# A change to a kernel

A Trainium2 kernel in raw Bass. Each change is traced through the code before it is run; then its result is given, and at the end why.

## The inputs

The reference program's inputs, by name, type and shape:

~~~text
L0_attn_X: float32 [1, 1024, 256]
L0_attn_Wq: float32 [256, 256]
L0_attn_Wk: float32 [256, 64]
L0_attn_Wv: float32 [256, 64]
L0_attn_Wo: float32 [256, 256]
L0_ffn_gate_weight: float32 [16, 256]
L0_ffn_expert_bias: float32 [16]
L0_ffn_gate_proj: float32 [16, 128, 256]
L0_ffn_up_proj: float32 [16, 128, 256]
L0_ffn_down_proj: float32 [16, 256, 128]
L0_ffn_shared_gate: float32 [128, 256]
L0_ffn_shared_up: float32 [128, 256]
L0_ffn_shared_down: float32 [256, 128]
L0_c: float32 [1, 256]
L0_wmod: float32 [256, 1536]
L1_attn_Wq: bfloat16 [4, 256, 256]
L1_attn_bq: bfloat16 [4, 256]
L1_attn_Wk: bfloat16 [4, 256, 256]
L1_attn_bk: bfloat16 [4, 256]
L1_attn_Wv: bfloat16 [4, 256, 256]
L1_attn_bv: bfloat16 [4, 256]
L1_attn_Wo: bfloat16 [4, 256, 256]
L1_attn_bo: bfloat16 [4, 256]
L1_ffn_gate_w: float32 [64, 256]
L1_ffn_gate_bias: float32 [64]
L1_ffn_w1: float32 [64, 64, 256]
L1_ffn_w2: float32 [64, 256, 64]
L1_ffn_shared_up: float32 [256, 256]
L1_ffn_shared_down: float32 [256, 256]
L1_c: float32 [1, 256]
L1_wmod: float32 [256, 1536]
~~~

## The kernel

This version passes the check below. Parts that the changes do not touch are left out, as marked.

~~~python
import concourse.bass as bass
from concourse import mybir
from concourse.alu_op_type import AluOpType as ALU
from contextlib import ExitStack
import numpy as np
F32 = mybir.dt.float32
F32R = mybir.dt.float32r
BF16 = mybir.dt.bfloat16
ACT = mybir.ActivationFunctionType
AX = mybir.AxisListType
P = 128
T = 1024
D = 256
NJ = T // P
NC = D // P
HALF = 512
NH = T // HALF
BANKS = 8
EPS = 1e-5
HEADS, KV_HEADS, DH = 32, 8, 8
GQ = HEADS // KV_HEADS
# ... lines 22 to 27 left out
LAYERS = 4
class Order:
    def __init__(self, eng, sem):
        self.eng, self.sem, self.done, self.peak = eng, sem, 0, 0
    def mark(self, ins):
        ins.then_inc(self.sem, 1)
        self.done = self.done + 1
        return ins
    def settle(self):
        self.eng.wait_ge(self.sem, self.done)
    def link(self, ins):
        self.mark(ins)
        self.settle()
class Chip:
    def __init__(self, nc, ctx):
        self.nc, self.ctx = nc, ctx
        self.ps = ctx.enter_context(nc.psum_tensor("ps", [P, BANKS, HALF], F32))
        self.xT = self.sb("xT", [P, NC, T])
        self.h_hi = self.sb("h_hi", [P, NC, T], F32R)
        self.h_lo = self.sb("h_lo", [P, NC, T], F32R)
        self.ident = self.sb("ident", [P, P])
        self.mods = [self.sb(f"mod{i}", [P, 12]) for i in range(2)]
        self.norm_sems = [self.sem("ln_" + s) for s in ("tok", "var", "sd", "rstd", "xna", "xnd", "back", "hi", "ord")]
        self.norms = 0
        self.warm, self.warmed = self.sb("warm", [P, 16]), 0
    def sb(self, name, shape, dt=F32, ctx=None):
        return (ctx or self.ctx).enter_context(self.nc.sbuf_tensor(name, shape, dt))
    def sem(self, name):
        return self.ctx.enter_context(self.nc.semaphore(name))
    def warm_up(self, function):
        self.nc.scalar.activation(self.warm[:, self.warmed:self.warmed + 1], self.ident[:, 0:1], function)
        self.warmed += 1
def mod_col(chip, layer, which, c):
    return chip.mods[layer][:, which * NC + c:which * NC + c + 1]
class Modulation:
    loaded = False
    def __init__(self, nc, chip, ctx, layer, c_cols, wmod):
        n = f"mo{layer}_"
        self.nc, self.chip, self.mod, self.c_cols, self.wmod = nc, chip, chip.mods[layer], c_cols, wmod
        self.w = chip.sb(n + "w", [P, NC, 6 * D], ctx=ctx)
        self.c_in = chip.sb(n + "c", [P, NC], ctx=ctx)
        self.c_act = chip.sb(n + "ca", [P, NC], ctx=ctx)
        self.tmp = chip.sb(n + "t", [P, 3, 2, NC], ctx=ctx)
        self.w_in, self.c_done, self.act_done, self.mm_done, self.ready, self.order_sem = (
            chip.sem(n + s) for s in ("w_in", "c_in", "act", "mm", "ready", "ord"))
# ... lines 73 to 88 left out
    def columns(self, dve, bank):
        nc, tmp = self.nc, self.tmp
        order = Order(dve, self.order_sem)
# ... lines 92 to 96 left out
        order.mark(nc.vector.tensor_scalar(scales, scales, 1.0, None, ALU.add))
        order.mark(nc.vector.tensor_scalar(sign, gates, 0.0, None, ALU.is_ge))
        order.link(nc.vector.tensor_scalar(minus, gates, -1.0, None, ALU.mult))
        order.mark(nc.vector.tensor_scalar(sign, sign, 2.0, -1.0, ALU.mult, ALU.add))
        order.link(nc.vector.tensor_tensor(size, gates, minus, ALU.max))
        order.link(nc.vector.tensor_scalar(size, size, 0.25, None, ALU.max))
        nc.vector.tensor_tensor(gates, sign, size, ALU.mult).then_inc(self.ready, 1)
        dve.wait_ge(self.ready, 1)
def first_load(nc, chip, x, ident, others):
    with ExitStack() as ctx:
        xt = chip.sb("x_tok", [P, NJ, D], ctx=ctx)
        x_in = [chip.sem(f"fl_x{i}") for i in range(NH)]
        id_in, turned = (chip.sem("fl_" + s) for s in ("id", "turned"))
# ... lines 110 to 122 left out
            for half in range(NH):
                pe.wait_ge(x_in[half], 16)
                for c in range(NC):
                    for q in range(4):
                        last = nc.tensor.transpose(chip.ps[:, half * NC + c, q * P:(q + 1) * P],
                                                   xt[:, half * 4 + q, c * P:(c + 1) * P], chip.ident[:])
                    last.then_inc(turned, 1)
        @block.vector
        def _(dve):
            for half in range(NH):
                for c in range(NC):
                    dve.wait_ge(turned, half * NC + c + 1)
                    nc.vector.tensor_copy(chip.xT[:, c, half * HALF:(half + 1) * HALF],
                                          chip.ps[:, half * NC + c, :])
def norm(nc, chip, tag, layer, shift, scale, beside, mod=None):
# ... lines 138 to 144 stand in the diff
        rstd = chip.sb(n + "rs", [P, NJ], ctx=ctx)
        nmr = chip.sb(n + "nm", [P, NJ], ctx=ctx)
        tok_ready, var_ready, sd_ready, rstd_ready, xn_act, xn_dve, back_ready, hi_ready, order_sem = chip.norm_sems
        k = chip.norms
        chip.norms += 1
        block = ctx.enter_context(nc.Block())
        @block.sync
        def _(sp):
            for weights in beside:
                if not weights.loaded:
                    weights.load(sp)
        @block.gpsimd
        def _(pool):
            for weights in beside:
                weights.split(pool)
        @block.tensor
        def _(pe):
            for j in range(NJ):
                for c in range(NC):
                    last = nc.tensor.transpose(chip.ps[:, j // 2, (j % 2) * D + c * P:(j % 2) * D + (c + 1) * P],
                                               chip.xT[:, c, j * P:(j + 1) * P], chip.ident[:])
                if j % 2:
                    last.then_inc(tok_ready, 1)
            if mod:
                mod.products(pe, BANKS - 1)
            for j in range(NJ):
                if mod and j == 4:
                    pe.wait_ge(mod.ready, 1)
                if j % 4 == 0:
                    pe.wait_ge(xn_act, 4 * k + j // 2 + 2)
                    pe.wait_ge(xn_dve, 4 * k + j // 2 + 2)
                for c in range(NC):
                    last = nc.tensor.transpose(chip.ps[:, 4 + (j // 4) * NC + c, (j % 4) * P:(j % 4 + 1) * P],
                                               xn[:, j, c * P:(c + 1) * P], chip.ident[:])
                if j % 4 == 3:
                    last.then_inc(back_ready, 1)
# ... lines 181 to 187 stand in the diff
                order.mark(nc.vector.bn_stats(st[:, j, :], chip.ps[:, j // 2, (j % 2) * D:(j % 2 + 1) * D]))
            order.settle()
            for j in range(NJ):
                last = order.mark(nc.vector.bn_aggr(mv[:, j, :], st[:, j, :]))
            order.settle()
            nc.vector.tensor_scalar(var[:], mv[:, :, 1], EPS, None, ALU.add).then_inc(var_ready, 1)
            dve.wait_ge(sd_ready, k + 1)
            order.link(nc.vector.reciprocal(r0[:], sd[:]))
            order.link(nc.vector.tensor_tensor(r1[:], r0[:], r0[:], ALU.mult))
            order.link(nc.vector.tensor_tensor(r1[:], r1[:], var[:], ALU.mult))
            order.link(nc.vector.tensor_scalar(r1[:], r1[:], -0.5, 1.5, ALU.mult, ALU.add))
            order.link(nc.vector.tensor_tensor(rstd[:], r0[:], r1[:], ALU.mult))
            nc.vector.scalar_tensor_tensor(nmr[:], mv[:, :, 0], -1.0, rstd[:], ALU.mult, ALU.mult)\
                .then_inc(rstd_ready, 1)
            for j in (2, 3, 6, 7):
                nc.vector.tensor_scalar(xn[:, j, :], chip.ps[:, j // 2, (j % 2) * D:(j % 2 + 1) * D],
                                        mv[:, j, 0:1], rstd[:, j:j + 1], ALU.subtract, ALU.mult)\
                    .then_inc(xn_dve, 1)
            if mod:
                mod.columns(dve, BANKS - 1)
# ... lines 208 to 218 stand in the diff
            if mod:
                mod.activate(act)
            chip.warm_up(ACT.Sqrt)
            act.wait_ge(var_ready, k + 1)
            nc.scalar.activation(sd[:], var[:], ACT.Sqrt).then_inc(sd_ready, 1)
            act.wait_ge(rstd_ready, k + 1)
            for j in (0, 1, 4, 5):
                nc.scalar.activation(xn[:, j, :], chip.ps[:, j // 2, (j % 2) * D:(j % 2 + 1) * D], ACT.Identity,
                                     bias=nmr[:, j:j + 1], scale=rstd[:, j:j + 1]).then_inc(xn_act, 1)
            if mod:
                act.wait_ge(mod.ready, 1)
# ... lines 230 to 238 stand in the diff
    for k in chunks:
        for w, m in ((w_hi, m_hi), (w_hi, m_lo), (w_lo, m_hi)):
            last = nc.tensor.matmul(pe_out, w(k), m(k), start=(i == 0), stop=(i == n - 1))
            i += 1
    return last
class Attention0Weights:
    loaded = True
    def __init__(self, nc, chip, ctx, wq, wk, wv, rep_q, rep_k, lanes):
        self.nc = nc
        self.sources = (wq, 0, D), (wk, D, D + 64), (wv, D + 64, D + 128)
        self.constants = rep_q, rep_k, lanes
        self.raw = chip.sb("ap_w", [P, NC, D + 2 * 64], ctx=ctx)
        self.wd = [chip.sb(f"ap_wd{i}", [P, NC, 5, 2, 64], F32R, ctx) for i in range(2)]
        self.wv = [chip.sb(f"ap_wv{i}", [P, NC, 64], F32R, ctx) for i in range(2)]
        self.rk = chip.sb("ap_rk", [P, KV_HEADS, P], ctx=ctx)
# ... lines 254 to 256 left out
        self.w_in, self.c_in, self.w_split, self.r_ready, self.order_sem = (
            chip.sem("ap_" + s) for s in ("w", "c", "split", "r", "sord"))
# ... lines 259 to 265 left out
    def split(self, pool, repq_r, id_r, ident):
        nc, order = self.nc, Order(pool, self.order_sem)
# ... lines 268 to 271 left out
        for k in range(NC):
            order.mark(nc.gpsimd.tensor_copy(self.wd[0][:, k], wide[k]))
        order.link(nc.gpsimd.tensor_copy(self.wv[0][:], v))
        for k in range(NC):
            order.mark(nc.gpsimd.tensor_tensor(self.wd[1][:, k], wide[k], self.wd[0][:, k].bitcast(F32),
                                               ALU.subtract))
        order.settle()
# ... lines 279 to 282 left out
        order.mark(nc.gpsimd.tensor_copy(self.rk_r[:], self.rk[:]))
        order.mark(nc.gpsimd.tensor_copy(id_r[:], ident[:]))
        order.settle()
        nc.gpsimd.tensor_copy(repq_r[:], self.rq[:]).then_inc(self.r_ready, 1)
class Attention0:
    loaded = True
    def __init__(self, nc, chip, ctx, weights_ctx, wq, wk, wv, wo, rep_q, rep_k, lanes):
        self.nc, self.chip, self.wo = nc, chip, wo
# ... lines 291 to 298 left out
        self.wo_in, self.zeroed = chip.sem("a_wo_in"), chip.sem("a_zeroed")
# ... lines 300 to 305 left out
def attention0_project(nc, chip, att):
    with ExitStack() as ctx:
        weights, qT, krep, vall = att.weights, att.qT, att.krep, att.vall
        wd, wvp, rk_r, lane = weights.wd, weights.wv, weights.rk_r, weights.lane
        hi = chip.sb("ap_hi", [P, 2, HALF], F32R, ctx)
        mm, hi_done, freed, rep_mm, v_mm, rep_a, rep_d, zeroed = (
            chip.sem("ap_" + s) for s in ("mm", "hi", "free", "rmm", "vmm", "ra", "rd", "z"))
# ... lines 313 to 323 left out
        def _(dve):
            for n, (t, half) in enumerate(JOBS):
                dve.wait_ge(hi_done, n + 1)
                nc.vector.scalar_tensor_tensor(qT[:, t, half * HALF:(half + 1) * HALF],
                                               hi[:, n % 2, :].bitcast(F32), lane[:, 0:1], chip.ps[:, n % 2, :],
                                               ALU.mult, ALU.add).then_inc(freed, 1)
# ... lines 330 to 333 left out
            for n in range(1, 2 * KV_HEADS, 2):
                dve.wait_ge(rep_mm, n + 1)
                nc.vector.tensor_scalar(krep[:, n // 2, HALF:T], chip.ps[:, 4 + n % 4, :], lane[:, 1:2], None,
                                        ALU.add).then_inc(rep_d, 1)
        @block.scalar
        def _(act):
            for n, (t, half) in enumerate(JOBS):
# ... lines 341 to 343 left out
                nc.scalar.activation(hi[:, n % 2, :], chip.ps[:, n % 2, :], ACT.Copy).then_inc(hi_done, 1)
            for n in range(0, 2 * KV_HEADS, 2):
                act.wait_ge(rep_mm, n + 1)
                nc.scalar.activation(krep[:, n // 2, 0:HALF], chip.ps[:, 4 + n % 4, :], ACT.Identity,
                                     bias=lane[:, 1:2]).then_inc(rep_a, 1)
        @block.tensor
        def _(pe):
            pe.wait_ge(weights.w_split, 1)
            for n, (t, half) in enumerate(JOBS):
                cols = slice(half * HALF, (half + 1) * HALF)
                if n >= 2:
                    pe.wait_ge(freed, n - 1)
                three_parts(chip.ps[:, n % 2, :], nc,
                            lambda k: wd[0][:, k, t, :, :], lambda k: wd[1][:, k, t, :, :],
                            lambda k: chip.h_hi[:, k, cols], lambda k: chip.h_lo[:, k, cols],
                            range(NC)).then_inc(mm, 1)
            for j in range(NJ):
                cols = slice(j * P, (j + 1) * P)
                last = three_parts(chip.ps[:, 2, j * 64:(j + 1) * 64], nc,
                                   lambda k: chip.h_hi[:, k, cols], lambda k: chip.h_lo[:, k, cols],
# ... lines 364 to 366 left out
            for n in range(2 * KV_HEADS):
                if n >= 4:
                    pe.wait_ge(rep_d if n % 2 else rep_a, (n - 4) // 2 + 1)
                nc.tensor.matmul(chip.ps[:, 4 + n % 4, :], rk_r[:, n // 2, :],
                                 qT[:, 4, (n % 2) * HALF:(n % 2 + 1) * HALF], start=True, stop=True)\
                    .then_inc(rep_mm, 1)
def attention0_core(nc, chip, att):
    ps = chip.ps
# ... lines 375 to 379 left out
    SLOTS = 4
    SCALE = float(DH) ** -0.5
    LASTG = KV_HEADS - 1
    with ExitStack() as ctx:
# ... lines 384 to 387 left out
        probs = chip.sb("ac_p", [P, SLOTS, GQ, HALF], ctx=ctx)
        ot = chip.sb("ac_ot", [P, 2, HALF], ctx=ctx)
# ... lines 390 to 393 left out
        names = ("score_mm", "exp_done", "pv_mm", "o_out", "o_turned", "o_done", "max_mm", "max_done", "m_ready",
                 "qa_mm", "qa_done", "qb_mm", "qb_done", "kk_done", "vg_done", "zeroed", "ord")
        (score_mm, exp_done, pv_mm, o_out, o_turned, o_done, max_mm, max_done, m_ready,
         qa_mm, qa_done, qb_mm, qb_done, kk_done, vg_done, zeroed, order_sem) = (
            chip.sem("ac_" + s) for s in names)
# ... lines 399 to 423 left out
        def _(pe):
            def max_block(slot, n):
                h, j, half = block_of(n)
                nc.tensor.matmul(ps[:, MAXB + n % 2, :], qa[slot][:, j * P:(j + 1) * P],
                                 kk[slot][:, h, half * HALF:(half + 1) * HALF], start=True, stop=True)\
                    .then_inc(max_mm, 1)
            def spread_q(pair, par, half):
                nc.tensor.matmul(ps[:, TRB, :], repq_r[:, par, :], qT[:, pair, half * HALF:(half + 1) * HALF],
                                 start=True, stop=True).then_inc(qa_mm, 1)
            def spread_q_max(pair, par, half):
                for q in range(4):
                    cols = slice(half * HALF + q * P, half * HALF + (q + 1) * P)
                    nc.tensor.matmul(ps[:, TRB, q * P:(q + 1) * P], repq_r[:, par, :], qT[:, pair, cols],
# ... lines 437 to 446 left out
            def values(g, par, s, part):
# ... lines 448 to 455 left out
                cols = slice(part * (HALF // 2), (part + 1) * (HALF // 2))
                for h in range(GQ):
                    last = nc.tensor.matmul(ps[h * QUAD:(h + 1) * QUAD, PVB, cols], vg[par][:, s % NJ, :],
                                            probs[:, s % SLOTS, h, cols], start=(s % NJ == 0 and part == 0),
# ... lines 460 to 481 left out
            def body(g, par, pair1, pair2):
# ... lines 483 to 492 left out
                for step in range(STEPS):
# ... lines 494 to 500 left out
                    for pair in range(2):
                        if step or not is_first(g):
                            pe.wait_ge(exp_done, g * (2 * STEPS) + (2 * step + pair - 1))
                        for h in (2 * pair, 2 * pair + 1):
                            last = nc.tensor.matmul(ps[:, h, :], kk[par][:, h, kt * P:(kt + 1) * P],
                                                    qb[par][:, qh * HALF:(qh + 1) * HALF], start=True, stop=True)
# ... lines 507 to 545 left out
        def _(act):
            def keep_q(dst, sem, done, value, half):
                act.wait_ge(sem, value)
                nc.scalar.activation(dst[:, half * HALF:(half + 1) * HALF], ps[:, TRB, :], ACT.Copy)\
                    .then_inc(done, 1)
# ... lines 551 to 556 left out
            def values_out(g, qh):
# ... lines 558 to 562 left out
                nc.scalar.activation(ot[:, qh, :], ps[:, PVB, :], ACT.Copy).then_inc(o_out, 1)
            def body(g, par, pair1, pair2):
                nxt = 1 - par
                for step in range(STEPS):
                    for pair in range(2):
                        act.wait_ge(score_mm, g * (2 * STEPS) + (2 * step + pair + 1))
                        if pair == 0 and (step >= SLOTS or not is_first(g)):
                            act.wait_ge(pv_mm, g * STEPS + (step - SLOTS + 1))
                        nc.scalar.activation(probs[:, step % SLOTS, 2 * pair:2 * pair + 2, :],
                                             ps[:, 2 * pair:2 * pair + 2, :], ACT.Exp, scale=SCALE)\
# ... lines 573 to 586 left out
        def _(dve):
            order = Order(dve, order_sem)
# ... lines 589 to 602 left out
            def outputs(g, qh):
                dve.wait_ge(o_turned, g * NH + (qh + 1))
                turned = ps[:, TRB, :].rearrange("p (q h r) -> p q h r", q=4, h=GQ)
                order.link(nc.vector.reciprocal(rinv[:], turned[:, :, :, DH]))
                cols = out[:, qh * 4:(qh + 1) * 4, bass.ds(g * (GQ * DH), GQ * DH)]
                nc.vector.tensor_tensor(cols.rearrange("p q (h d) -> p q h d", h=GQ), turned[:, :, :, 0:DH],
                                        rinv[:].unsqueeze(3).to_broadcast([P, 4, GQ, DH]), ALU.mult)\
# ... lines 610 to 618 left out
            base = order.done
            MARKS = 2 * 2 + 2
            def body(g, par, pair1, pair2):
                order.done = base if is_first(g) else g * MARKS + (base - 3)
# ... lines 623 to 660 left out
def attention0_output(nc, chip, att):
    with ExitStack() as ctx:
# ... lines 663 to 665 left out
        w_split, turned, hi_done, lo_done, mm, order_sem = (
            chip.sem("ao_" + s) for s in ("ws", "turned", "hi", "lo", "mm", "ord"))
        block = ctx.enter_context(nc.Block())
        @block.vector
        def _(dve):
            order = Order(dve, order_sem)
# ... lines 672 to 674 left out
            for i in range(NH * NC):
                half, c = i // NC, i % NC
                cols = slice(half * HALF, (half + 1) * HALF)
                dve.wait_ge(hi_done, i + 1)
                nc.vector.tensor_tensor(chip.h_lo[:, c, cols], chip.ps[:, i, :], chip.h_hi[:, c, cols].bitcast(F32),
                                        ALU.subtract).then_inc(lo_done, 1)
            for i in range(NH * NC):
                half, c = i // NC, i % NC
                cols = slice(half * HALF, (half + 1) * HALF)
                dve.wait_ge(mm, i + 1)
                nc.vector.scalar_tensor_tensor(chip.xT[:, c, cols], chip.ps[:, 4 + i, :], mod_col(chip, 0, 2, c),
                                               chip.xT[:, c, cols], ALU.mult, ALU.add)
        @block.scalar
        def _(act):
            for i in range(NH * NC):
                half, c = i // NC, i % NC
                act.wait_ge(turned, i + 1)
                nc.scalar.activation(chip.h_hi[:, c, half * HALF:(half + 1) * HALF], chip.ps[:, i, :], ACT.Copy)\
                    .then_inc(hi_done, 1)
        @block.tensor
        def _(pe):
# ... lines 696 to 702 left out
            for i in range(NH * NC):
                half, c = i // NC, i % NC
                cols = slice(half * HALF, (half + 1) * HALF)
                pe.wait_ge(lo_done, (half + 1) * NC)
                three_parts(chip.ps[:, 4 + i, :], nc,
                            lambda k: w_hi[:, k, c * P:(c + 1) * P], lambda k: w_lo[:, k, c * P:(c + 1) * P],
                            lambda k: chip.h_hi[:, k, cols], lambda k: chip.h_lo[:, k, cols],
                            range(NC)).then_inc(mm, 1)
class Router:
    loaded = False
    BANK = 6
    def __init__(self, nc, chip, ctx, tag, gate_w, gate_b, tri, n_experts, n_groups, top_groups, top_k, scaling):
        self.nc, self.chip, self.sources, E, G = nc, chip, (gate_w, gate_b, tri), n_experts, n_groups
# ... lines 716 to 718 left out
        sb = lambda name, shape, dt=F32: chip.sb(n + name, shape, dt, ctx)
        self.raw, self.hi, self.lo = sb("w", [P, NC, E]), sb("wh", [P, NC, E], F32R), sb("wl", [P, NC, E], F32R)
        self.bias, self.tri = sb("b", [P, E]), sb("tri", [P, G, G])
# ... lines 722 to 730 left out
        (self.w_in, self.b_in, self.w_split, self.split_order, self.logit_mm, self.sig_done, self.score_turned,
         self.kept, self.cw_ready, self.turned, self.ready, self.order_sem) = (
            chip.sem(n + s) for s in ("w", "b", "ws", "so", "lg", "sg", "st", "kp", "cwr", "tu", "rdy", "ord"))
    def load(self, sp):
# ... lines 735 to 737 left out
        sp.dma_start(self.bias[:], gate_b.rearrange("(a e) -> a e", a=1).to_broadcast([P, E])).then_inc(self.b_in, 16)
        sp.dma_start(self.tri[:], tri[:, 0:G, 0:G]).then_inc(self.b_in, 16)
    def split(self, pool):
        order = Order(pool, self.split_order)
        pool.wait_ge(self.w_in, 16)
        order.link(self.nc.gpsimd.tensor_copy(self.hi[:], self.raw[:]))
        self.nc.gpsimd.tensor_tensor(self.lo[:], self.raw[:], self.hi[:].bitcast(F32), ALU.subtract)\
            .then_inc(self.w_split, 1)
    def logits(self, pe):
        chip, E = self.chip, self.E
        pe.wait_ge(self.w_split, 1)
        for half in range(NH):
            cols = slice(half * HALF, (half + 1) * HALF)
            three_parts(chip.ps[0:E, self.BANK + half, :], self.nc,
                        lambda k: self.hi[:, k, :], lambda k: self.lo[:, k, :],
                        lambda k: chip.h_hi[:, k, cols], lambda k: chip.h_lo[:, k, cols],
# ... lines 754 to 768 left out
    def scores(self, act):
        for half in range(NH):
            act.wait_ge(self.logit_mm, half + 1)
            self.nc.scalar.activation(self.scoreT[:, half * HALF:(half + 1) * HALF],
                                      self.chip.ps[0:self.E, self.BANK + half, :], ACT.Sigmoid)\
                .then_inc(self.sig_done, 1)
    def choose(self, dve, between):
# ... lines 776 to 778 left out
        score, biased, bias, tri_t, gsum, gmask, gfill, cmp_a, cmp_b, masked, replaced, best, wsum, winv, cw = (
            self.score, self.biased, self.bias, self.tri, self.gsum, self.gmask, self.gfill, self.cmp_a, self.cmp_b,
            self.masked, self.replaced, self.best, self.wsum, self.winv, self.cw)
        order = Order(dve, self.order_sem)
        tt, ts = nc.vector.tensor_tensor, nc.vector.tensor_scalar
        order.mark(nc.vector.memset(cw[:].bitcast(mybir.dt.uint32), 0))
# ... lines 785 to 787 left out
        order.link(tt(biased[:], turned, bias[:].unsqueeze(1).to_broadcast([P, NJ, E]), ALU.add))
# ... lines 789 to 791 left out
        order.mark(tt(top[0][0][:], a0, a1, ALU.max))
        order.link(tt(top[0][1][:], a0, a1, ALU.min))
        for lv in range(1, len(top)):
            hi, lo = top[lv - 1][0], top[lv - 1][1]
            order.mark(tt(top[lv][2][:], hi[:, :, 0::2], hi[:, :, 1::2], ALU.min))
            order.mark(tt(top[lv][3][:], lo[:, :, 0::2], lo[:, :, 1::2], ALU.max))
            order.link(tt(top[lv][0][:], hi[:, :, 0::2], hi[:, :, 1::2], ALU.max))
            order.link(tt(top[lv][1][:], top[lv][2][:], top[lv][3][:], ALU.max))
        between()
        order.link(tt(gsum[:].rearrange("p j g -> p (j g)"), top[-1][0][:, :, 0], top[-1][1][:, :, 0], ALU.add))
# ... lines 802 to 804 left out
        order.mark(tt(cmp_a[:], other, own, ALU.is_gt))
        order.link(tt(cmp_b[:], other, own, ALU.is_ge))
        order.link(tt(cmp_b[:], cmp_b[:], tri_t[:].unsqueeze(1).to_broadcast([P, NJ, G, G]), ALU.mult))
        between()
        order.link(tt(cmp_a[:], cmp_a[:], cmp_b[:], ALU.max))
        order.link(nc.vector.tensor_reduce(gmask[:], cmp_a[:], AX.X, ALU.add))
        order.link(ts(gmask[:], gmask[:], float(top_groups), None, ALU.is_lt))
        between()
        order.link(ts(gfill[:], gmask[:], BIG, -BIG, ALU.mult, ALU.add))
        m4 = masked[:].rearrange("p j (g e) -> p (j g) e", g=G)
        wide = [P, JG, ES]
        order.link(tt(m4, b, gmask[:].rearrange("p j g -> p (j g)").unsqueeze(2).to_broadcast(wide), ALU.mult))
        order.link(tt(m4, m4, gfill[:].rearrange("p j g -> p (j g)").unsqueeze(2).to_broadcast(wide), ALU.add))
        between()
        for j in range(NJ):
            order.mark(nc.vector.max(best[:, j, :], masked[:, j, :]))
        order.settle()
        between()
        order.link(nc.vector.memset(best[:, :, top_k:8], -BIG))
        for j in range(NJ):
            order.mark(nc.vector.match_replace(replaced[:, j, :], best[:, j, :], masked[:, j, :], -BIG))
        order.settle()
# ... lines 827 to 829 left out
        order.link(tt(masked[:], masked[:], score[:], ALU.mult))
        order.link(nc.vector.tensor_reduce(wsum[:], masked[:], AX.X, ALU.add))
        order.link(ts(wsum[:], wsum[:], 1e-20, None, ALU.add))
        order.link(nc.vector.reciprocal(winv[:], wsum[:]))
        order.link(ts(winv[:], winv[:], scaling, None, ALU.mult))
        between()
        order.link(tt(masked[:], masked[:], winv[:].unsqueeze(2).to_broadcast([P, NJ, E]), ALU.mult))
# ... lines 837 to 839 left out
    def keep(self, dve):
        for half in range(NH):
            dve.wait_ge(self.turned, half + 1)
            self.nc.vector.tensor_copy(self.cwT[:, half * HALF:(half + 1) * HALF],
                                       self.chip.ps[:, self.BANK + half, :]).then_inc(self.ready, 1)
class Experts:
    loaded = False
    SLOTS = 3
    def __init__(self, nc, chip, ctx, tag, source, gated, n_plain, e2):
# ... lines 849 to 854 left out
        self.raw = [chip.sb(f"{n}raw{i}", [P, wall], ctx=ctx) for i in range(self.SLOTS)]
        self.w_hi = [chip.sb(f"{n}wh{i}", [P, wall], F32R, ctx) for i in range(self.SLOTS)]
        self.w_lo = [chip.sb(f"{n}wl{i}", [P, wall], F32R, ctx) for i in range(self.SLOTS)]
        self.pick = [chip.sb(f"{n}pk{i}", [P, P], F32R, ctx) for i in range(self.SLOTS)]
        self.e2_t = chip.sb(n + "e2", [P, 64], ctx=ctx)
        self.zero = chip.sb(n + "zero", [P, 1], ctx=ctx)
        self.w_in = [chip.sem(f"{n}win{i}") for i in range(self.SLOTS)]
        self.e2_in, self.w_split, self.down_mm, self.order_sem = (chip.sem(n + s) for s in ("e2", "ws", "dm", "po"))
        self.loops = (self.n_units - self.SLOTS) // self.SLOTS
    def first_units(self, body):
        for e in range(self.SLOTS):
            body(e, e, 0, e < self.n_plain)
    def later_units(self, eng, body):
        with eng.Fori(0, self.loops) as i:
            for u in range(self.SLOTS):
                body(i * self.SLOTS + (self.SLOTS + u), u, i + 1, False)
        for e in range(self.SLOTS * (self.loops + 1), self.n_units):
            body(e, e % self.SLOTS, e // self.SLOTS, False)
# ... lines 873 to 875 left out
    def load_unit(self, sp, e, slot, before):
        if not (isinstance(before, int) and before == 0):
            sp.wait_ge(self.w_split, e - (self.SLOTS - 1))
        sp.dma_start(self.raw[slot][:], self.source[e]).then_inc(self.w_in[slot], 16)
    def split_unit(self, pool, order, e, slot, before, plain):
        nc, n_plain = self.nc, self.n_plain
        raw, w_hi, w_lo, pick = self.raw[slot], self.w_hi[slot], self.w_lo[slot], self.pick[slot]
        order.done = e + 1 if plain else e * 2 + (1 - n_plain) if n_plain <= 1 else e * 2 - (n_plain - 1)
        if not (isinstance(before, int) and before == 0):
            pool.wait_ge(self.down_mm, e * 2 - (2 * self.SLOTS - 2))
        pool.wait_ge(self.w_in[slot], before * 16 + 16)
        def keep(dst, src, zeros):
            order.link(nc.gpsimd.tensor_tensor(dst, src, zeros, ALU.add))
# ... lines 889 to 900 left out
    def split(self, pool):
        order = Order(pool, self.order_sem)
# ... lines 903 to 905 left out
def experts(nc, chip, tag, exp, layer, router, mod=None):
    NP, cwT = exp.n_plain, router.cwT
    gated, n_units, UPS, WUP, WSLOTS, units = exp.gated, exp.n_units, exp.ups, exp.wup, exp.SLOTS, exp.units
    w_hi, w_lo, pick, w_split, down_mm = exp.w_hi, exp.w_lo, exp.pick, exp.w_split, exp.down_mm
    n = f"e{tag}_"
    with ExitStack() as ctx:
        a = chip.sb(n + "a", [P, 2, HALF], ctx=ctx)
        t = chip.sb(n + "t", [P, 2, HALF], ctx=ctx)
        hf = chip.sb(n + "hf", [P, 2, HALF], ctx=ctx)
        hh = chip.sb(n + "hh", [P, 2, HALF], F32R, ctx)
        hl = chip.sb(n + "hl", [P, 2, HALF], F32R, ctx)
        first_mm, up_mm, pick_mm, a_done, t_done, hf_done, hh_done, hl_done = (
            chip.sem(n + s) for s in ("fm", "um", "bm", "a", "t", "hf", "hh", "hl"))
# ... lines 919 to 925 left out
        def _(pool):
            for u in range(2 * NP):
# ... lines 928 to 930 left out
                nc.gpsimd.tensor_tensor(hl[:, u % 2, :], hf[:, u % 2, :], hh[:, u % 2, :].bitcast(F32), ALU.subtract)\
                    .then_inc(hl_done, 1)
            order = Order(pool, exp.order_sem)
# ... lines 934 to 940 left out
        def _(pe):
            def up(e, par, half, plain):
                cols = slice(half * HALF, (half + 1) * HALF)
                u = e * 2 + half
                now = not first(e)
                for m in range(UPS):
# ... lines 947 to 952 left out
                    three_parts(chip.ps[:, bank, :], nc,
                                lambda k: w_hi[par][:, (m * NC + k) * P:(m * NC + k + 1) * P],
                                lambda k: w_lo[par][:, (m * NC + k) * P:(m * NC + k + 1) * P],
                                lambda k: chip.h_hi[:, k, cols], lambda k: chip.h_lo[:, k, cols],
# ... lines 957 to 963 left out
                if not plain:
# ... lines 965 to 970 left out
                    nc.tensor.matmul(chip.ps[:, pick_bank(half), :], pick[par][:], cwT[:, cols],
# ... lines 972 to 993 left out
        def _(act):
            def body(e, par, before, plain):
                for half in range(2):
# ... lines 997 to 1003 left out
                    if plain:
# ... lines 1005 to 1007 left out
                        nc.scalar.activation(hf[:, half, :], (t if gated else a)[:, half, :],
                                             ACT.Copy if gated else ACT.Square).then_inc(hf_done, 1)
# ... lines 1010 to 1012 left out
                    nc.scalar.activation(hh[:, half, :], hf[:, half, :], ACT.Copy).then_inc(hh_done, 1)
# ... lines 1014 to 1021 left out
        def _(dve):
            def times_up(u, half):
                dve.wait_ge(a_done, u + 1)
                dve.wait_ge(up_mm, u + 1)
                nc.vector.tensor_tensor(t[:, half, :], a[:, half, :], chip.ps[:, 5, :], ALU.mult).then_inc(t_done, 1)
            def inner(e, half):
# ... lines 1028 to 1034 left out
                else:
                    dve.wait_ge(a_done, u + 1)
                    dve.wait_ge(pick_mm, u - (2 * NP - 1))
                    nc.vector.tensor_tensor(t[:, half, :], a[:, half, :], chip.ps[:, 6 + half, :], ALU.mult)\
# ... lines 1039 to 1041 left out
                nc.vector.tensor_tensor(hf[:, half, :], other[:, half, :], picked, ALU.mult).then_inc(hf_done, 1)
            def low(e, half):
# ... lines 1044 to 1046 left out
                nc.vector.tensor_tensor(hl[:, half, :], hf[:, half, :], hh[:, half, :].bitcast(F32), ALU.subtract)\
# ... lines 1048 to 1065 left out
            for half in range(NH):
                dve.wait_ge(down_mm, 2 * n_units - 1 + half)
                for c in range(NC):
                    cols = slice(half * HALF, (half + 1) * HALF)
                    nc.vector.scalar_tensor_tensor(chip.xT[:, c, cols], chip.ps[:, c * NH + half, :],
                                                   mod_col(chip, layer, 5, c), chip.xT[:, c, cols], ALU.mult, ALU.add)
class Attention1Weights:
    loaded = False
    SCALE = float(D) ** -0.5
    def __init__(self, nc, chip, ctx, matrices, biases):
# ... lines 1076 to 1079 left out
        self.w_in, self.wo_in, self.b_in, self.w_ready, self.order_sem = (
            chip.sem("b_" + s) for s in ("win", "woin", "bin", "wok", "sord"))
# ... lines 1082 to 1092 left out
    def split(self, pool):
        pool.wait_ge(self.w_in, 48)
        for m in (1, 0, 2):
            if m == 0:
                op = self.nc.gpsimd.tensor_scalar(self.w[:, m], self.raw[:, m], self.SCALE, None, ALU.mult)
# ... lines 1098 to 1100 left out
def attention1(nc, chip, weights):
    ps = chip.ps
# ... lines 1103 to 1107 left out
    SLOTS = 3
    with ExitStack() as ctx:
# ... lines 1110 to 1117 left out
        nm = chip.sb("b_nm", [P, SLOTS], ctx=ctx)
        rs = chip.sb("b_rs", [P, SLOTS], ctx=ctx)
        ri = chip.sb("b_ri", [P, SLOTS], ctx=ctx)
        pr = chip.sb("b_p", [P, SLOTS, T], ctx=ctx)
# ... lines 1122 to 1126 left out
        names = ("wook", "bok", "pj", "pjh", "pjl", "vm", "vh", "vl", "sm", "mx", "ex",
                 "nr", "tm", "th", "tl", "om", "oh", "ol", "fm", "fh", "fl", "ord")
        (wo_ready, b_ready, pj_mm, pj_hi, pj_lo, v_mm, v_his, v_los, s_mm, s_max, s_exp,
         s_norm, t_mm, t_hi, t_lo, o_mm, o_hi, o_lo, f_mm, f_hi, f_lo, osem) = (
            chip.sem("b_" + s) for s in names)
        block = ctx.enter_context(nc.Block())
        def halfcols(half):
            return slice(half * HALF, (half + 1) * HALF)
# ... lines 1135 to 1149 left out
        def _(pe):
# ... lines 1151 to 1155 left out
            def project(blocks):
                for n, m, c, half, bank in blocks:
                    wc = [w[:, m, k, c * P:(c + 1) * P] for k in range(NC)]
                    two_parts(ps[:, bank, :], [wc[0], wc[0], wc[1], wc[1]],
                              [x[:, k, halfcols(half)] for k in range(NC) for x in (chip.h_hi, chip.h_lo)])\
                        .then_inc(pj_mm, 1)
            def project_v(half):
                for bank in range(2):
                    for u in range(2):
                        rows = slice((half * 4 + bank * 2 + u) * P, (half * 4 + bank * 2 + u + 1) * P)
                        last = two_parts(ps[:, T_BANK + bank, u * D:(u + 1) * D],
                                         [x[:, k, rows] for k in range(NC) for x in (chip.h_hi, chip.h_lo)],
                                         [w[:, 2, 0, :], w[:, 2, 0, :], w[:, 2, 1, :], w[:, 2, 1, :]])
                    last.then_inc(v_mm, 1)
            def layer(i, last_layer):
# ... lines 1171 to 1184 left out
                def turn(j):
# ... lines 1186 to 1190 left out
                    for kt in range(NJ):
                        last = nc.tensor.transpose(ps[:, T_BANK + kt // 4, (kt % 4) * P:(kt % 4 + 1) * P],
                                                   pr[:, j % SLOTS, kt * P:(kt + 1) * P], chip.ident[:])
# ... lines 1194 to 1246 left out
            with pe.Fori(0, LAST) as i:
                layer(i, False)
            layer(LAST, True)
        @block.scalar
        def _(act):
            def take_weights(m, scale, sem):
                nc.scalar.activation(w[:, m], w_raw[:, m], ACT.Copy, scale=scale).then_inc(sem, 1)
            def keep(blocks, i):
                for n, m, c, half, bank in blocks:
                    act.wait_ge(pj_mm, i * PJ + (n + 1))
                    nc.scalar.activation(qk_hi[:, m, c, halfcols(half)], ps[:, bank, :], ACT.Identity,
                                         bias=b[:, m, c:c + 1]).then_inc(pj_hi, 1)
            def keep_v(half, i):
                for bank in range(2):
                    act.wait_ge(v_mm, i * VB + (half * 2 + bank + 1))
                    j = half * 4 + bank * 2
                    nc.scalar.activation(v_hi[:, j:j + 2, :], ps[:, T_BANK + bank, :].rearrange("p (j d) -> p j d", j=2),
                                         ACT.Copy).then_inc(v_his, 1)
            def layer(i, last_layer):
                def exps(j):
                    act.wait_ge(s_max, i * NJ + (j + 1))
                    if j >= SLOTS:
                        act.wait_ge(t_mm, i * NJ + (j - SLOTS + 1))
                    u = j % SLOTS
                    nc.scalar.activation(pr[:, u, :], ps[:, score_banks(j), :], ACT.Exp,
                                         bias=nm[:, u:u + 1], accum_out=rs[:, u:u + 1]).then_inc(s_exp, 1)
                def keep_turned(j):
                    act.wait_ge(t_mm, i * NJ + (j + 1))
                    nc.scalar.activation(pt_hi[:, :, j * P:(j + 1) * P],
                                         ps[:, T_BANK:T_BANK + 2, :].rearrange("p b (k q) -> p (b k) q", q=P),
                                         ACT.Copy).then_inc(t_hi, 1)
                def keep_values(half, c):
                    if half + c == 0:
                        act.wait_ge(b_ready, i * 2 + 2)
                    act.wait_ge(o_mm, i * OB + (half * NC + c + 1))
                    nc.scalar.activation(a_hi[:, c, halfcols(half)], ps[:, O_BANK + c, :], ACT.Identity,
                                         bias=b[:, 2, c:c + 1]).then_inc(o_hi, 1)
                def keep_h(half):
                    for c in range(NC):
                        act.wait_ge(f_mm, i * OB + (half * NC + c + 1))
                        nc.scalar.activation(chip.h_hi[:, c, halfcols(half)], ps[:, SECOND + c, :], ACT.Identity,
                                             bias=b[:, 3, c:c + 1]).then_inc(f_hi, 1)
                keep(K_SECOND, i)
# ... lines 1290 to 1298 stand in the diff
                    if j in (3, 4, 5) and not last_layer:
                        act.wait_ge(v_mm, i * VB + VB)
                        act.wait_ge(w_in, i * 48 + 96)
                        take_weights(j - 3, SCALE if j == 3 else 1.0, w_ready)
                    if j >= NJ - 2:
                        keep_values(0, j - (NJ - 2))
                keep_turned(NJ - 2)
                if not last_layer:
                    keep_h(0)
                keep_turned(NJ - 1)
                if not last_layer:
                    act.wait_ge(b_ready, i * 2 + 3)
                    keep(K_FIRST, i + 1)
                keep_values(1, 0)
                keep_values(1, 1)
                if not last_layer:
# ... lines 1315 to 1322 left out
            with act.Fori(0, LAST) as i:
                layer(i, False)
            layer(LAST, True)
        @block.vector
        def _(dve):
            order = Order(dve, osem)
            MARKS = NJ
            def low(dst, psum, bias, hi, sem):
                nc.vector.scalar_tensor_tensor(dst, psum, bias, hi.bitcast(F32), ALU.add, ALU.subtract)\
                    .then_inc(sem, 1)
# ... lines 1333 to 1335 left out
                    low(qk_lo[:, m, c, halfcols(half)], ps[:, bank, :], b[:, m, c:c + 1],
                        qk_hi[:, m, c, halfcols(half)], pj_lo)
            def keep_v(half, i):
                for bank in range(2):
                    dve.wait_ge(v_his, i * VB + (half * 2 + bank + 1))
                    j = half * 4 + bank * 2
                    nc.vector.tensor_tensor(v_lo[:, j:j + 2, :], ps[:, T_BANK + bank, :].rearrange("p (j d) -> p j d", j=2),
                                            v_hi[:, j:j + 2, :].bitcast(F32), ALU.subtract).then_inc(v_los, 1)
            def take_biases(m, i):
                nc.vector.tensor_copy(b[:, m:m + 2, :], b_all[:, m:m + 2, i, :]).then_inc(b_ready, 1)
                dve.wait_ge(b_ready, i * 2 + (1 if m == 0 else 2))
            def layer(i, last_layer):
                order.done = i * MARKS + base
                def maxima(j):
                    dve.wait_ge(s_mm, i * NJ + (j + 1))
# ... lines 1351 to 1360 stand in the diff
                    dve.wait_ge(t_hi, i * NJ + (j + 1))
                    cols = slice(j * P, (j + 1) * P)
                    nc.vector.tensor_tensor(pt_lo[:, :, cols],
                                            ps[:, T_BANK:T_BANK + 2, :].rearrange("p b (k q) -> p (b k) q", q=P),
                                            pt_hi[:, :, cols].bitcast(F32), ALU.subtract).then_inc(t_lo, 1)
                def low_values(half, c):
                    dve.wait_ge(o_hi, i * OB + (half * NC + c + 1))
                    low(a_lo[:, c, halfcols(half)], ps[:, O_BANK + c, :], b[:, 2, c:c + 1],
                        a_hi[:, c, halfcols(half)], o_lo)
                def low_h(half):
                    for c in range(NC):
                        dve.wait_ge(f_hi, i * OB + (half * NC + c + 1))
                        low(chip.h_lo[:, c, halfcols(half)], ps[:, SECOND + c, :], b[:, 3, c:c + 1],
                            chip.h_hi[:, c, halfcols(half)], f_lo)
                def residual(half):
                    for c in range(NC):
                        dve.wait_ge(f_mm, i * OB + (half * NC + c + 1))
                        nc.vector.scalar_tensor_tensor(chip.xT[:, c, halfcols(half)], ps[:, SECOND + c, :],
                                                       mod_col(chip, 1, 2, c), chip.xT[:, c, halfcols(half)],
                                                       ALU.mult, ALU.add).then_inc(f_lo, 1)
                keep(K_SECOND, i)
                keep(Q_SECOND, i)
                take_biases(2, i)
                if not last_layer:
                    take_biases(0, i + 1)
# ... lines 1386 to 1397 stand in the diff
                    for c in range(NC):
                        order.mark(nc.vector.tensor_scalar(chip.xT[:, c, :], chip.xT[:, c, :], gb[:, c:c + 1], None,
                                                           ALU.add))
                    order.settle()
                low_values(0, 1)
                low_turned(NJ - 2)
                if last_layer:
                    residual(0)
                else:
                    low_h(0)
                low_turned(NJ - 1)
                if not last_layer:
                    keep(K_FIRST, i + 1)
                low_values(1, 0)
                low_values(1, 1)
# ... lines 1413 to 1421 left out
            order.mark(nc.vector.tensor_scalar(b_all[:, 0], b_raw[:, 0], SCALE, None, ALU.mult))
# ... lines 1423 to 1427 left out
            base = order.done
            with dve.Fori(0, LAST) as i:
                layer(i, False)
            layer(LAST, True)
def store(nc, chip, out):
    with ExitStack() as ctx:
        o = chip.sb("s_o", [P, NJ, D], ctx=ctx)
        turned, kept, stored = (chip.sem("s_" + s) for s in ("turned", "kept", "stored"))
        block = ctx.enter_context(nc.Block())
        dst = out.rearrange("a (j p) d -> p (a j) d", p=P)
# ... lines 1438 to 1452 left out
        def _(sp):
            for b in range(2):
                sp.wait_ge(kept, 2 * b + 2)
                sp.dma_start(dst[:, 4 * b:4 * b + 4, :], o[:, 4 * b:4 * b + 4, :]).then_inc(stored, 16)
# ... lines 1457 to 1461 left out
        chip = Chip(nc, ctx)
# ... lines 1463 to 1518 left out
def kernel(**inputs):
# ... lines 1520 to 1522 left out
    cols = lambda v: v.reshape(NC, P).T
    bias = lambda v: v.reshape(LAYERS, NC, P).transpose(0, 2, 1)
    args = {
        "x": a["L0_attn_X"], "c0": cols(a["L0_c"]), "wmod0": a["L0_wmod"],
# ... lines 1527 to 1530 left out
        "c1": cols(a["L1_c"]), "wmod1": a["L1_wmod"],
        "wq1": a["L1_attn_Wq"], "bq1": bias(a["L1_attn_bq"]), "wk1": a["L1_attn_Wk"], "bk1": bias(a["L1_attn_bk"]),
        "wv1": a["L1_attn_Wv"], "bv1": bias(a["L1_attn_bv"]), "wo1": a["L1_attn_Wo"], "bo1": bias(a["L1_attn_bo"]),
# ... lines 1534 to 1545 left out
~~~

## The check

Each version is built for the chip and then run in the instruction-level simulator with its race detector on. The run must end, and the outputs must be finite and agree with the reference within bounds. A version can fail by a data race, a semaphore race, a deadlock, NaN or inf, wrong values, a read of memory that it has not written, or a refusal by the build. The simulator fills memory that was never written with NaN and refuses most reads of bytes that still belong to an earlier tile. The race detector takes semaphore waits and drains, with what follows from them, as order. Queue order serves between TensorE's matmuls and transposes, except in the row-tile case below; on another engine it does not order a compute instruction's write after an earlier compute instruction's read, whatever the distance. It also counts as data races, when nothing orders them, two engines on one PSUM bank and 32-partition quadrant, reads included; two matmuls from different row tiles of one tiling mode into one bank and quadrant; and two Pool instructions in which different Q7 cores both read or both write the same 16 partitions, the cores being counted from each operand's start partition. A wait on an engine's compute instruction covers its earlier compute instructions. Most reads of SBUF or PSUM bytes last written under another tensor's name are refused, padding included.

## Change 1, to the kernel above

~~~diff
--- before.py
+++ after.py
@@ -138,7 +138,7 @@
     n = f"ln{tag}_"
     with ExitStack() as ctx:
         xn = chip.sb(n + "xn", [P, NJ, D], ctx=ctx)
-        hf = chip.sb(n + "hf", [P, 2, HALF], ctx=ctx)
+        hf = chip.sb(n + "hf", [P, NH * NC, HALF], ctx=ctx)
         st = chip.sb(n + "st", [P, NJ, 6], ctx=ctx)
         mv = chip.sb(n + "mv", [P, NJ, 2], ctx=ctx)
         var, sd, r0, r1 = (chip.sb(n + s, [P, NJ], ctx=ctx) for s in ("var", "sd", "r0", "r1"))
@@ -181,7 +181,7 @@
         @block.vector
         def _(dve):
             order = Order(dve, order_sem)
-            order.done = k * (2 * NJ + 5 + NH * NC)
+            order.done = k * (2 * NJ + 5 + NH * NC // 2)
             for j in range(NJ):
                 if j % 2 == 0:
                     dve.wait_ge(tok_ready, 4 * k + j // 2 + 1)
@@ -208,11 +208,13 @@
             for i in range(NH * NC):
                 half, c = i // NC, i % NC
                 cols = slice(half * HALF, (half + 1) * HALF)
-                dve.wait_ge(hi_ready, 4 * k + i + 1)
-                order.link(nc.vector.tensor_scalar(hf[:, i % 2, :], chip.ps[:, 4 + i, :],
-                                                   mod_col(chip, layer, scale, c), mod_col(chip, layer, shift, c),
-                                                   ALU.mult, ALU.add))
-                nc.vector.tensor_tensor(chip.h_lo[:, c, cols], hf[:, i % 2, :],
+                if i % 2:
+                    dve.wait_ge(back_ready, 2 * k + half + 1)
+                    order.link(nc.vector.tensor_scalar(hf[:, i, :], chip.ps[:, 4 + i, :],
+                                                       mod_col(chip, layer, scale, c), mod_col(chip, layer, shift, c),
+                                                       ALU.mult, ALU.add))
+                dve.wait_ge(hi_ready, 6 * k + (2, 3, 5, 6)[i])
+                nc.vector.tensor_tensor(chip.h_lo[:, c, cols], hf[:, i, :],
                                         chip.h_hi[:, c, cols].bitcast(F32), ALU.subtract)
         @block.scalar
         def _(act):
@@ -230,9 +232,10 @@
             for i in range(NH * NC):
                 half, c = i // NC, i % NC
                 act.wait_ge(back_ready, 2 * k + half + 1)
-                nc.scalar.activation(chip.h_hi[:, c, half * HALF:(half + 1) * HALF], chip.ps[:, 4 + i, :],
-                                     ACT.Identity, bias=mod_col(chip, layer, shift, c),
-                                     scale=mod_col(chip, layer, scale, c)).then_inc(hi_ready, 1)
+                dests = [chip.h_hi[:, c, half * HALF:(half + 1) * HALF]] + ([] if i % 2 else [hf[:, i, :]])
+                for dst in dests:
+                    nc.scalar.activation(dst, chip.ps[:, 4 + i, :], ACT.Identity, bias=mod_col(chip, layer, shift, c),
+                                         scale=mod_col(chip, layer, scale, c)).then_inc(hi_ready, 1)
 def three_parts(pe_out, nc, w_hi, w_lo, m_hi, m_lo, chunks, last_inc=None):
     n = 3 * len(chunks)
     i = 0
@@ -1290,9 +1293,9 @@
                 keep(Q_SECOND, i)
                 keep_v(1, i)
                 for j in range(NJ):
-                    exps(j)
                     if j >= 2:
                         keep_turned(j - 2)
+                    exps(j)
                     if j == 2:
                         act.wait_ge(wo_in, i * 16 + 16)
                         take_weights(3, 1.0, wo_ready)
@@ -1351,10 +1354,13 @@
                     u = j % SLOTS
                     nc.vector.tensor_reduce(nm[:, u:u + 1], ps[:, score_banks(j), :], AX.XY, ALU.max, negate=True)\
                         .then_inc(s_max, 1)
-                def normalise(j):
+                def invert(j):
                     dve.wait_ge(s_exp, i * NJ + (j + 1))
                     u = j % SLOTS
-                    order.link(nc.vector.reciprocal(ri[:, u:u + 1], rs[:, u:u + 1]))
+                    order.mark(nc.vector.reciprocal(ri[:, u:u + 1], rs[:, u:u + 1]))
+                def normalise(j):
+                    u = j % SLOTS
+                    order.settle()
                     nc.vector.tensor_scalar(pr[:, u, :], pr[:, u, :], ri[:, u:u + 1], None, ALU.mult)\
                         .then_inc(s_norm, 1)
                 def low_turned(j):
@@ -1386,12 +1392,14 @@
                 keep_v(1, i)
                 maxima(0)
                 for j in range(1, NJ):
+                    invert(j - 1)
                     maxima(j)
                     normalise(j - 1)
                     if j >= 2:
                         low_turned(j - 2)
                     if j == NJ - 2:
                         low_values(0, 0)
+                invert(NJ - 1)
                 normalise(NJ - 1)
                 if last_layer:
                     order.link(nc.vector.tensor_tensor(gb[:], b[:, 3, :], chip.mods[1][:, 2 * NC:3 * NC], ALU.mult))
~~~

### Trace

1. The hunks in order.
 - `hf` in `norm` grows from `[P, 2, HALF]` to `[P, NH * NC, HALF]`, from 4096 to 8192 bytes per partition.
 - `order.done` in `norm` starts from `k * (2 * NJ + 5 + NH * NC // 2)`.
 - The DVE tail of `norm` computes `hf[:, i, :]` only for odd i. It waits on `back_ready` before that read of PSUM bank 4+i, and on `hi_ready` at `6 * k + (2, 3, 5, 6)[i]` before the subtraction.
 - The ACT tail of `norm` writes `h_hi` for every i and also `hf[:, i, :]` for even i, each with a `hi_ready` increment.
 - ACT in `attention1`: `keep_turned(j - 2)` moves ahead of `exps(j)`.
 - DVE in `attention1`: `normalise` splits into `invert` (reciprocal, marked) and `normalise` (settle, multiply).
 - The DVE loop calls `invert(j - 1)` before `maxima(j)`, and `invert(NJ - 1)` before the last `normalise`.

2. Size of `hf`. Growth is 4096 bytes per partition while `norm` is open. Several tensors alive beside it are in lines left out, so no total can be formed. No verdict can rest on space.

3. Count for `order`. Do the marks per norm match the new base? There are 8 from `bn_stats`, 8 from `bn_aggr`, 5 links in the rstd chain, and now links only for i = 1 and 3. That makes 8 + 8 + 5 + 2 = 23, and `2 * 8 + 5 + 4 // 2` is 23. For k = 1 the count begins at 23. The base agrees.

4. Count for `hi_ready`. ACT with k = 0 increments as follows: i=0 `h_hi` → 1, `hf[0]` → 2; i=1 `h_hi` → 3; i=2 `h_hi` → 4, `hf[2]` → 5; i=3 `h_hi` → 6. The table (2, 3, 5, 6) names the last needed write for each i. The next norm starts at 6, matching `6 * k`. Every increment comes from the one ACT queue, so the waits are unambiguous.

5. Writers of `hf`. Slots 0 and 2 come from ACT, and DVE reads them after `hi_ready` 2 and 5. Slots 1 and 3 come from DVE through `order.link`, which waits before the subtraction. Each slot is written once per norm, so no slot is reused within it. The operands are legal: ACT reads PSUM and writes F32 in SBUF, with per-partition scale and bias columns.

6. PSUM access in the tail. The old DVE line was `dve.wait_ge(hi_ready, 4 * k + i + 1)` before reading `chip.ps[:, 4 + i, :]`, so ACT had finished its read of bank 4+i. The new line before that read is `dve.wait_ge(back_ready, 2 * k + half + 1)`. Does anything else keep ACT and DVE off the same bank? First norm, k = 0:
 - DVE, i=0: waits `hi_ready` ≥ 2, subtracts `hf[0]` and `h_hi`, all in SBUF.
 - DVE, i=1: waits `back_ready` ≥ 1, already met because ACT's i=0 work waited on it, then reads bank 5 with `tensor_scalar`.
 - ACT, i=1: `act.wait_ge(back_ready, 1)`, then `activation` reads bank 5 into `h_hi[:, 1, 0:512]` and raises `hi_ready` to 3.
 DVE waits for `hi_ready` ≥ 3 only after its `tensor_scalar` and link. `hi_ready` ≥ 2 covers ACT's two reads of bank 4, not its read of bank 5. ACT does not wait on DVE at all here.

7. Could another edge order these two reads? The only semaphores in the tail are `back_ready` (raised by PE), `hi_ready` (raised by ACT) and `order_sem` (raised by DVE, waited on by DVE). None puts DVE's bank 5 read before or after ACT's bank 5 read. Both cover all 128 partitions, hence the same four quadrants. The Trainium skill's page on PSUM states that ScalarE and VectorE reading the same bank and quadrant at once raise `PSUM_COLLISION`, reads included. The check counts that pair as a data race.

8. The second half repeats it. At i=3 DVE has `hi_ready` ≥ 5, which covers ACT's reads of bank 6, not its read of bank 7, then reads bank 7 after `back_ready` ≥ 2. ACT's i=3 activation reads bank 7 and gives `hi_ready` 6 afterwards. The pair is equally unordered, in every norm.

9. Timing in a run. ACT starts its bank 5 read right after the instruction that raises `hi_ready` to 2. DVE starts its bank 5 read after one subtraction of 512 columns. Whether they overlap in time varies, but the detector goes by waits, and no wait relates them.

10. `attention1` ACT order. Does `keep_turned(j - 2)` ahead of `exps(j)` make a cycle in the printed lines? For j = 2, `keep_turned(0)` waits `t_mm` ≥ 1. The turn consumes `pr` slot 0 after `normalise(0)`, which DVE runs in its j = 1 trip after `invert(0)` and `maxima(1)`. `invert(0)` needs `exps(0)` and `maxima(1)` needs the score matmul, neither behind ACT's j = 2 trip. For j = 5, `keep_turned(3)` needs `normalise(3)` in DVE trip 4, which needs `exps(3)` and, through trip 3's `low_turned(1)`, `keep_turned(1)`; both are earlier on ACT. For j = 7, `keep_turned(5)` needs `normalise(5)` in trip 6, after `exps(5)`. No cycle shows. The PE's own order inside `layer` is left out.

11. `invert` and `normalise`. `invert(j - 1)` waits `s_exp` ≥ j, so `rs` and `pr` of slot (j-1)%3 are written; `normalise(j - 1)` follows on the same DVE queue and settles the reciprocal. The reciprocals' marks stay at 8 per layer, equal to `MARKS = NJ`. Is `ri` overwritten while an older multiply reads it? For `invert(3)`, the `s_exp` of block 3 follows ACT's wait `t_mm` ≥ 1. That turn reads `pr` slot 0 as normalised; its wait on `s_norm` is in lines left out. The chain is the one that reached the reciprocal before the split. `maxima(j)` rewrites `nm` of slot j%3, last read by `exps(j - 3)`, and `invert(j - 1)` has waited for a later `s_exp`.

12. Weighing. Counts, `hf` writers and the softmax split hold on the printed lines. Space and the PE order stay unseen. The fault met first is in the first `norm`: DVE's `tensor_scalar` and ACT's `activation` both read PSUM bank 5 with nothing between them, and bank 7 repeats it. The forecast is a data race by PSUM bank conflict.

Verdict before the run: it fails with a data race (chance of passing: 3 in 100).

### Result

The version failed with a data race.

~~~text
PsumBankConflict: PSUM bank conflict (core 0): DVE READ(ps) and the earlier Activation READ(ps) both use PSUM bank 5, partitions 0-31, and nothing orders them: the earlier instruction is Activation instruction #10 and engine DVE is only synchronized with Activation instructions through #9.
Prior Instruction I-280 : ACT Activation wait:S[ln_back]>=1 out=[dt.float32r@h_hi_set+1024:[[2048, 128], [1, 512]]] in=[dt.float32@ps_set+2560:[[4096, 128], [1, 512]], dt.float32@mod0_set+1:[[12, 128], [1, 1]], dt.float32@mod0_set+3:[[12, 128], [1, 1]], 0] func=ActivationFunctionType.Identity  update:S[ln_hi]++1
Current Instruction I-252 : DVE TensorScalarPtr wait:S[ln_back]>=1 out=[dt.float32@ln0a_hf_set+512:[[2048, 128], [1, 512]]] in=[dt.float32@ps_set+2560:[[4096, 128], [1, 512]], dt.float32@mod0_set+3:[[12, 128], [1, 1]], dt.float32@mod0_set+1:[[12, 128], [1, 1]]] op0=AluOpType.mult reverse0=False op1=AluOpType.add reverse1=False apply_transpose=False is_tensor_scalar_addr=False is_scalar_tensor_tensor=False is_tensor_tensor_scan=False negate_second_output=False  update:S[ln_ord]++1
~~~

## Trying a fix

Step 6 found this fault: I-280 is ACT's activation on bank 5 and I-252 is DVE's `tensor_scalar`; DVE's `hi_ready` wait reaches only Activation #9, not #10. Waiting for 6k+3 and 6k+6 before the DVE reads cures banks 5 and 7 (step 8).

~~~diff
--- before.py
+++ after.py
@@ -209,10 +209,9 @@
                 half, c = i // NC, i % NC
                 cols = slice(half * HALF, (half + 1) * HALF)
+                dve.wait_ge(hi_ready, 6 * k + (2, 3, 5, 6)[i])
                 if i % 2:
-                    dve.wait_ge(back_ready, 2 * k + half + 1)
                     order.link(nc.vector.tensor_scalar(hf[:, i, :], chip.ps[:, 4 + i, :],
                                                        mod_col(chip, layer, scale, c), mod_col(chip, layer, shift, c),
                                                        ALU.mult, ALU.add))
-                dve.wait_ge(hi_ready, 6 * k + (2, 3, 5, 6)[i])
                 nc.vector.tensor_tensor(chip.h_lo[:, c, cols], hf[:, i, :],
                                         chip.h_hi[:, c, cols].bitcast(F32), ALU.subtract)
~~~

Before DVE reads bank 5 or 7, `hi_ready` covers ACT's only read of that bank, and that read in turn followed `back_ready`. ACT waits on nothing from DVE here, so no cycle arises, and both counts stay. The larger `hf` fits at least in the first norm. What remains open is `attention1`: left-out PE lines may rely on `exps(j)` preceding `keep_turned(j - 2)`. That risk is moderate. Chance of passing: 84 in 100.

The patched version passed the check.

The run confirms that the patched `norm` and the kept `attention1` hunks pass the check together; neither was tested alone, and the patched version was not run on a chip. The patch cures the fault: ACT's read of each odd bank now comes first. It gives up the overlap of DVE's odd scaling with ACT's read of the same bank. Another place to mend is ACT's odd read, which could instead wait for DVE's earlier read. The forecast's doubt about `attention1` was a guess at left-out PE lines.

## Why change 1 failed

The deciding rule stands in the check's text and on the Trainium skill's PSUM page: ScalarE and VectorE on one bank and quadrant at once collide, reads included. Before the change, `dve.wait_ge(hi_ready, 4 * k + i + 1)` protected these lines, since ACT had finished with the bank when DVE read it. On a chip, overlapping reads would raise `PSUM_COLLISION` and mostly return wrong data. Whether they overlap in a given run depends on timing.

The trace in hindsight. Step 6 decided it, by setting the lost `hi_ready` wait against the new `back_ready` wait, and step 7 ruled out other edges. The counts in steps 3 and 4 hold. Step 8's bank 7 was not reached by the failing run. Step 2's space doubt is settled, since the program was built and simulated with the larger `hf`. Steps 10 and 11 rested in part on left-out PE lines; the patched version keeps those `attention1` changes and passes, so the simulator accepts them, which says nothing of a chip.

To carry over. When a change replaces a wait on one engine's PSUM read with a wait on the matrix engine's write, check whether ScalarE and VectorE still access that bank and quadrant with nothing ordering them. Two reads conflict too.
